# Rotary embedding for q and k: the second "swap" projection is replaced by a lane shuffle on VectorE, with the tile schedule, semaphores, weights and sine table adjusted to match

A Trainium2 kernel in raw Bass, reviewed for correctness before it was run.

## The reference

~~~python
import numpy as np
import jax
import jax.numpy as jnp
def _softmax(x, axis=-1):
    return jax.nn.softmax(x, axis=axis)
def _gelu(x):
    return jax.nn.gelu(x, approximate=True)
def _silu(x):
    return jax.nn.silu(x)
def _sigmoid(x):
    return jax.nn.sigmoid(x)
def _layernorm(x, axis=-1, eps=1e-05):
    m = jnp.mean(x, axis=axis, keepdims=True)
    v = jnp.var(x, axis=axis, keepdims=True)
    return (x - m) / jnp.sqrt(v + eps)
def _scatter_add(tgt, idx, src, axis=0):
    return tgt.at[idx].add(src)
def _segment_sum(src, seg, n):
    return jax.ops.segment_sum(src, seg, n)
kernel_name = 'mk_seq_preln_d1_jaxref_r8_5cc6df'
def setup_inputs(seed: int=0):
    np.random.seed(seed)
    _w = jnp.asarray
    def _L0_attn_setup():
        import jax, jax.numpy as jnp
        import numpy as np
        HEADS = 16
        DIM_HEAD = 64
        ROT_DIM = 32
        SCALE = DIM_HEAD ** (-0.5)
        def _rope(x):
            n = x.shape[2]
            inv_freq = 1.0 / 10000.0 ** (jnp.arange(0, ROT_DIM, 2, dtype=jnp.float32) / ROT_DIM)
            ang = jnp.arange(n, dtype=jnp.float32)[:, None] * inv_freq[None, :]
            cos, sin = (jnp.cos(ang), jnp.sin(ang))
            x_rot, x_pass = (x[..., :ROT_DIM], x[..., ROT_DIM:])
            x1 = x_rot[..., 0::2]
            x2 = x_rot[..., 1::2]
            y1 = x1 * cos - x2 * sin
            y2 = x2 * cos + x1 * sin
            y = jnp.stack([y1, y2], axis=-1).reshape(x_rot.shape)
            return jnp.concatenate([y, x_pass], axis=-1)
        key = jax.random.key(seed)
        ks = jax.random.split(key, 5)
        b, n, d = (4, 256, 128)
        inner = HEADS * DIM_HEAD
        return {'queries': jax.random.normal(ks[0], (b, n, d), jnp.float32), 'Wq': jax.random.normal(ks[1], (d, inner), jnp.float32) * d ** (-0.5), 'Wkv': jax.random.normal(ks[2], (d, 2 * inner), jnp.float32) * d ** (-0.5), 'Wout': jax.random.normal(ks[3], (inner, d), jnp.float32) * inner ** (-0.5), 'bout': jnp.zeros((d,), jnp.float32)}
    _L0_attn_in = _L0_attn_setup()
    def _L0_ffn_setup():
        import jax, jax.numpy as jnp
        import numpy as np
        D_MODEL, D_FF, RANK = (128, 512, 32)
        B, S = (4, 512)
        key = jax.random.key(seed)
        ks = jax.random.split(key, 7)
        return {'x': jax.random.normal(ks[0], (B, S, D_MODEL), dtype=jnp.float32), 'U1': jax.random.normal(ks[1], (D_MODEL, RANK), dtype=jnp.float32) * 0.02, 'V1': jax.random.normal(ks[2], (RANK, D_FF), dtype=jnp.float32) * 0.02, 'b1': jnp.zeros((D_FF,), dtype=jnp.float32), 'U2': jax.random.normal(ks[3], (D_FF, RANK), dtype=jnp.float32) * 0.02, 'V2': jax.random.normal(ks[4], (RANK, D_MODEL), dtype=jnp.float32) * 0.02, 'b2': jnp.zeros((D_MODEL,), dtype=jnp.float32)}
    _L0_ffn_in = _L0_ffn_setup()
    _d = {'L0_attn_queries': _L0_attn_in['queries'], 'L0_attn_Wq': _L0_attn_in['Wq'], 'L0_attn_Wkv': _L0_attn_in['Wkv'], 'L0_attn_Wout': _L0_attn_in['Wout'], 'L0_attn_bout': _L0_attn_in['bout'], 'L0_ffn_U1': _L0_ffn_in['U1'], 'L0_ffn_V1': _L0_ffn_in['V1'], 'L0_ffn_b1': _L0_ffn_in['b1'], 'L0_ffn_U2': _L0_ffn_in['U2'], 'L0_ffn_V2': _L0_ffn_in['V2'], 'L0_ffn_b2': _L0_ffn_in['b2']}
    _x0 = _d['L0_attn_queries']
    _d['L0_attn_queries'] = jax.random.normal(jax.random.fold_in(jax.random.key(seed), 1), (4, 1024, 128), dtype=_x0.dtype)
    del _x0
    return _d
def reference(L0_attn_queries, L0_attn_Wq, L0_attn_Wkv, L0_attn_Wout, L0_attn_bout, L0_ffn_U1, L0_ffn_V1, L0_ffn_b1, L0_ffn_U2, L0_ffn_V2, L0_ffn_b2):
    def _L0_attn_ref(queries, Wq, Wkv, Wout, bout):
        import jax, jax.numpy as jnp
        import numpy as np
        HEADS = 16
        DIM_HEAD = 64
        ROT_DIM = 32
        SCALE = DIM_HEAD ** (-0.5)
        def _rope(x):
            n = x.shape[2]
            inv_freq = 1.0 / 10000.0 ** (jnp.arange(0, ROT_DIM, 2, dtype=jnp.float32) / ROT_DIM)
            ang = jnp.arange(n, dtype=jnp.float32)[:, None] * inv_freq[None, :]
            cos, sin = (jnp.cos(ang), jnp.sin(ang))
            x_rot, x_pass = (x[..., :ROT_DIM], x[..., ROT_DIM:])
            x1 = x_rot[..., 0::2]
            x2 = x_rot[..., 1::2]
            y1 = x1 * cos - x2 * sin
            y2 = x2 * cos + x1 * sin
            y = jnp.stack([y1, y2], axis=-1).reshape(x_rot.shape)
            return jnp.concatenate([y, x_pass], axis=-1)
        b, n, _ = queries.shape
        q = queries @ Wq
        kv = queries @ Wkv
        k, v = jnp.split(kv, 2, axis=-1)
        split_heads = lambda t: t.reshape(b, n, HEADS, DIM_HEAD).transpose(0, 2, 1, 3)
        q, k, v = (split_heads(q), split_heads(k), split_heads(v))
        q, k = (_rope(q), _rope(k))
        sim = jnp.einsum('bhid,bhjd->bhij', q, k) * SCALE
        attn = jax.nn.softmax(sim, axis=-1)
        out = jnp.einsum('bhij,bhjd->bhid', attn, v)
        out = out.transpose(0, 2, 1, 3).reshape(b, n, HEADS * DIM_HEAD)
        return out @ Wout + bout
    def _L0_ffn_ref(x, U1, V1, b1, U2, V2, b2):
        import jax, jax.numpy as jnp
        import numpy as np
        D_MODEL, D_FF, RANK = (128, 512, 32)
        B, S = (4, 512)
        P = jnp.einsum('bsd,dr->bsr', x, U1)
        H = jax.nn.gelu(jnp.einsum('bsr,rf->bsf', P, V1) + b1)
        Q = jnp.einsum('bsf,fr->bsr', H, U2)
        return jnp.einsum('bsr,rd->bsd', Q, V2) + b2
    x = L0_attn_queries
    x = x + _L0_attn_ref(_layernorm(x, axis=-1), L0_attn_Wq, L0_attn_Wkv, L0_attn_Wout, L0_attn_bout)
    x = x + _L0_ffn_ref(_layernorm(x, axis=-1), L0_ffn_U1, L0_ffn_V1, L0_ffn_b1, L0_ffn_U2, L0_ffn_V2, L0_ffn_b2)
    return x
_drawn_inputs = setup_inputs
def setup_inputs(seed=0):
    import zlib
    import numpy as np
    out = dict(_drawn_inputs(seed))
    spreads = {'L0_attn_bout': (0.0, 0.1), 'L0_ffn_b1': (0.0, 0.8), 'L0_ffn_b2': (0.0, 0.336)}
    factors = {'L0_ffn_U1': 8.0, 'L0_ffn_V1': 8.0, 'L0_ffn_U2': 8.0, 'L0_ffn_V2': 8.0}
    for name, (base, spread) in spreads.items():
        noise = np.random.default_rng([zlib.crc32(name.encode()), seed]).standard_normal(out[name].shape)
        drawn = base * np.exp(spread * noise) if base else spread * noise
        out[name] = jnp.asarray(drawn.astype(out[name].dtype))
    for name, factor in factors.items():
        out[name] = (out[name] * factor).astype(out[name].dtype)
    return out
~~~

## The kernel before

This version passed the check below.

Parts that the change does not touch are left out, as marked.

~~~python
from contextlib import ExitStack
import numpy as np
import concourse.bass as bass
from concourse import mybir
from concourse.alu_op_type import AluOpType as ALU
ACT = mybir.ActivationFunctionType
AX = mybir.AxisListType.X
F32, F16, BF16 = mybir.dt.float32, mybir.dt.float16, mybir.dt.bfloat16
B, N, D = 4, 1024, 128
HEADS, DH, ROT = 16, 64, 32
FF, RANK = 512, 32
P = 128
TILES = B * N // P
KT = N // P
GH = 4
GROUPS = B * HEADS // GH
GPB = HEADS // GH
QW = 256
SLOTS = GH * N // QW
VW = 2 * DH + 1
VP = VW + 1
WSCALE = 16.0
MSCALE = 4096.0
EXP_SCALE = DH ** -0.5 / (WSCALE * WSCALE)
EPS = 1e-5
UNITS = 16
HALF = 8
FOLDS = 4
HAND = 6 * 16
PV_LAG = 5
LEAD = 24
CHUNK = 4
FC = TILES // CHUNK
EARLY = (B - 1) * KT // CHUNK
PROJ_AT = [(p // 4, p % 4) for p in range(7, 38, 2)]
PROJ = [(w, c, t) for w in "qk" for c in range(2) for t in ("rot", "swap", "pass")] + [("v", c, "v") for c in range(4)]
OUT_AT = {(4, 2): ("turn", 1, 0), (5, 2): ("turn", 1, 1), (6, 2): ("out", 1, 0), (8, 2): ("out", 1, 1),
          (12, 0): ("turn", 0, 0), (12, 2): ("turn", 0, 1), (13, 0): ("out", 0, 0), (13, 2): ("out", 0, 1)}
PRE_CHUNKS = KT // CHUNK
TURN_X0_AT = [(9, 2), (10, 0), (10, 2), (11, 0), (14, 0), (14, 2)]
APPLY_AT = [(8, 3), (9, 1), (9, 3), (10, 1), (13, 1), (13, 3)]
BIAS_AT = [(9, 3), (10, 3), (11, 1), (11, 3), (14, 1), (14, 3)]
TURN_X_AT = [(c + 2, 1) for c in range(EARLY)]
DOWN_AT = [(c + 3, 0) for c in range(EARLY)]
MAX_AT = [(3, 2), (7, 2), (11, 2), (15, 2)]
HAND_ORDER = [("qk", 3), ("v", 3), ("qk", 0), ("qk", 1), ("v", 0), ("v", 1), ("qk", 2), ("v", 2)]
# ... lines 47 to 65 left out
PRE_TILES = len(PROJ) + 2
FIRST_TILES = len(tiles_of(True, False))
MID_TILES = len(tiles_of(False, False))
assert PRE_TILES % 2 == 0 and FIRST_TILES % 2 == 0 and MID_TILES % 2 == 0
class Iteration:
# ... lines 71 to 76 left out
    def at(self, k, s):
        return [(n, t[2], t[3]) for n, t in enumerate(self.tiles) if t[:2] == (k, s)]
    def back(self, k, s, by):
        p = 4 * k + s - by
        return self.at(p // 4, p % 4) if p >= 0 else []
def build(nc, x_d, wq_d, wkv_d, wout_d, bout_d, u1_d, v1_d, b1_d, u2_d, v2_d, b2_d, rope_d, ident_d, out_d):
    with ExitStack() as ctx:
        def sb(name, shape, dt):
            return ctx.enter_context(nc.sbuf_tensor(name, shape, dt))
        def pb(name, shape, dt):
            return ctx.enter_context(nc.psum_tensor(name, shape, dt))
        def sem(name):
            return ctx.enter_context(nc.semaphore(name))
        X = sb("X", [P, TILES, D], F32)
        XT = sb("XT", [P, 2, B * N], F16)
        WQK = sb("WQK", [P, 2, 2, 3, HEADS * ROT], F16)
        WV = sb("WV", [P, 2, HEADS * DH], F16)
        WO = sb("WO", [P, HEADS * DH // P, D], F32)
        ROPE = sb("ROPE", [P, 2, N], F32)
        IDENT = sb("IDENT", [P, P], F32)
        IDENT16 = sb("IDENT16", [P, P], F16)
        BO = sb("BO", [P, D], F32)
        B2 = sb("B2", [P, D], F32)
        B1 = sb("B1", [P, FF // P], F32)
        B1R = sb("B1R", [FF // P, P], F32)
# ... lines 102 to 104 left out
        V2 = sb("V2", [2 * RANK, D], F32)
        U1P = sb("U1P", [P, 2, 3, RANK], F16)
        V1P = sb("V1P", [3 * RANK, FF], F16)
        U2P = sb("U2P", [P, FF // P, 2, RANK], F16)
        WRAW = sb("WRAW", [P, 3, HEADS * DH], F32)
        QK = sb("QK", [P, GH, 4, N], F16)
        KHH = QK[:, :, 0, :]
        KL1 = QK[:, :, 1, :]
        QHL = QK[:, :, 2, :]
        QHM = QK[:, :, 3, :]
        V = sb("V", [P, GH, KT * VP], F16)
        STAGE = sb("STAGE", [P, 4, 2, N], F16)
        KS, QS = STAGE[:, 0:2, :, :], STAGE[:, 2:4, :, :]
        VS = sb("VS", [P, GH, KT * VP], F16)
        T1 = sb("T1", [P, 512], F32)
        T2 = sb("T2", [P, 512], F32)
        YR = sb("YR", [P, 512], F32)
        PF = sb("PF", [P, 4, 1024], F32)
        PR = sb("PR", [P, 4, 1024], F16)
        OS = sb("OS", [P, 2, 2, VW], F32)
        ON = sb("ON", [P, 2, DH], F32)
        RS = sb("RS", [P, 2, 1], F32)
        MINUS_ONE = sb("MINUS_ONE", [P, 2, 1], F32)
        OG = sb("OG", [P, 2, KT, P], F32)
        OT = sb("OT", [P, N], F32)
        MS = sb("MS", [P, 2, HALF // 2, N], F16)
        MN = sb("MN", [P, 2, KT], F16)
        ST = sb("ST", [P, TILES, 6], F32)
        MV = sb("MV", [P, TILES, 2], F32)
        VE = sb("VE", [P, TILES], F32)
        MINUS_HALF = sb("MINUS_HALF", [P, TILES], F32)
        RSTD = sb("RSTD", [P, TILES], F32)
        XN = PF[:, :, :].rearrange("p a (t d) -> p (a t) d", d=D)
        XN2 = WRAW[:, :, :].rearrange("p a (t d) -> p (a t) d", d=D)
        DOWN = STAGE[:, 0:2, :, :].rearrange("p a b c -> p (a b c)")
        H = [QK[:, h, :, :].rearrange("p a b -> p (a b)").bitcast(F32) for h in range(2)]
        HR = [QK[:, 2, 2 * a:2 * a + 2, :].rearrange("p a b -> p (a b)") for a in range(2)]
        QT = QK[:, 3, :, :].rearrange("p a b -> p (a b)").bitcast(F32)
        S = [pb(f"S{n}", [P, 2, QW], F32) for n in range(2)]
        M = [pb(f"M{n}", [P, 512], F32) for n in range(2)]
        O = [pb(f"O{n}", [P, 2, 256], F32) for n in range(2)]
        T = [pb(f"TILE{n}", [P, 512], F32) for n in range(2)]
        HB = [s[:, :, :].rearrange("p a b -> p (a b)") for s in S] + [m[:, :] for m in M]
        x_in = [sem(f"x_in{b}") for b in range(B)]
        w_in, wo_in, small_in, rope_in = sem("w_in"), sem("wo_in"), sem("small_in"), sem("rope_in")
        stats, aggr, var_eps, rstd, xn_made = (sem(n) for n in ("stats", "aggr", "var_eps", "rstd", "xn_made"))
        xt_made, xt_hi, xt_lo = sem("xt_made"), sem("xt_hi"), sem("xt_lo")
        w_hi, w_lo, w_swap, set_up, bias_in = sem("w_hi"), sem("w_lo"), (sem("q_swap"), sem("k_swap")), sem("set_up"), sem("bias_in")
        tile_made = sem("tile_made")
        rot_read, rot_sum, rot_hi, rot_lo = sem("rot_read"), sem("rot_sum"), sem("rot_hi"), sem("rot_lo")
        pass_hi, pass_lo, v_hi, v_lo = sem("pass_hi"), sem("pass_lo"), sem("v_hi"), sem("v_lo")
        turned, added, max_row = sem("turned"), sem("added"), sem("max_row")
        handed = [sem(f"handed{h}") for h in range(GH)]
        v_handed = [sem(f"v_handed{h}") for h in range(GH)]
        unit_made, unit_copied, folded, max_found = (sem(n) for n in ("unit_made", "unit_copied", "folded", "max_found"))
        scored, exped, rest_made = sem("scored"), sem("exped"), sem("rest_made")
        pv_done, o_copied, o_sum, normed = sem("pv_done"), sem("o_copied"), sem("o_sum"), sem("normed")
        f_w_hi, f_w_lo, f_xn = (sem(f"f_{n}") for n in ("w_hi", "w_lo", "xn"))
        f_xt_hi, f_xt_lo, f_down_hi, f_down_lo = (sem(f"f_{n}") for n in ("xt_hi", "xt_lo", "down_hi", "down_lo"))
        f_h, f_gelu, f_rest, f_q, f_qt, f_y, f_out, f_bias = (
            sem(f"f_{n}") for n in ("h", "gelu", "rest", "q", "qt", "y", "out", "bias"))
        stored = sem("stored")
        powers_set = sem("powers_set")
        b1_turned, b1_copied = sem("b1_turned"), sem("b1_copied")
        SMALL = 10 * 16
        def wait(e, s, value):
            if not (isinstance(value, int) and value <= 0):
                e.wait_ge(s, value)
        def freed(kind, args, it):
            if kind == "proj":
                w, c, t = args
                g = it.i + 1
                if t in ("rot", "swap"):
                    return rot_read, g * 8 + ("qk".index(w) * 2 + c) * 2 + (t == "swap") + 1
                if t == "pass":
                    return pass_lo, g * 4 + "qk".index(w) * 2 + c + 1
                return v_lo, g * 4 + c + 1
            if kind == "turn_x":
                return (xt_lo, f_xt_lo)[args[0]], args[1] + 1
            if kind == "down":
                return f_down_lo, args + 1
            if kind == "max":
                return max_row, (it.i * GH + 1 + args[0]) * 2 + args[1] + 1
            chunk, half = args
            nth = (it.i * 2 - chunk) * 2 + half + 1
            return (turned if kind == "turn" else added), nth
        def before(it, n):
            if n >= 2:
# ... lines 193 to 195 left out
            return Iteration(it.i - 1).tiles[n - 2][2:], Iteration(it.i - 1)
        def rows_of(nth):
            return (nth * KT, (nth + 1) * KT) if nth < B else ((nth - B) * CHUNK, (nth - B + 1) * CHUNK)
        def normalised(phase, t):
            if phase == 0:
                return XN[:, t, :] if t < KT else XN2[:, t - KT, :]
            return XN2[:, t, :] if t < EARLY * CHUNK else XN[:, t - EARLY * CHUNK, :]
        def ln_stats(e, nth):
            if nth < B:
                e.wait_ge(x_in[nth], 16)
            for t in range(*rows_of(nth)):
                bs = e.bn_stats(ST[:, t, :], X[:, t, :])
            bs.then_inc(stats, 1)
        def ln_aggr(e, nth):
            t0, t1 = rows_of(nth)
            e.wait_ge(stats, nth + 1)
            for t in range(t0, t1):
                ba = e.bn_aggr(MV[:, t, :], ST[:, t, :])
            ba.then_inc(aggr, 1)
            e.wait_ge(aggr, nth + 1)
            e.tensor_scalar(VE[:, t0:t1], MV[:, t0:t1, 1], EPS, None, ALU.add).then_inc(var_eps, 1)
        def ln_rstd(e, nth):
            t0, t1 = rows_of(nth)
            e.wait_ge(var_eps, nth + 1)
            e.tensor_tensor(RSTD[:, t0:t1], VE[:, t0:t1], MINUS_HALF[:, t0:t1], ALU.pow).then_inc(rstd, 1)
        def ln_apply(e, phase, c):
            e.wait_ge(rstd, (B + c if phase else c * CHUNK // KT) + 1)
            for t in range(CHUNK * c, CHUNK * c + CHUNK):
                ts = e.tensor_scalar(normalised(phase, t), X[:, t, :], MV[:, t, 0:1], RSTD[:, t:t + 1],
                                     ALU.subtract, ALU.mult)
            ts.then_inc((xn_made, f_xn)[phase], 1)
        def proj_tile(e, args, g, bank):
            w, c, t = args
            gi, b = g % GPB, g // GPB
            if w == "v":
                for r in range(2):
                    rows = bass.ds(b * N + (2 * c + r) * P, P)
                    cols = bass.ds(gi * GH * DH, GH * DH)
                    for n, (xp, wp) in enumerate(((0, 0), (0, 1), (1, 0))):
                        mm = e.matmul(T[bank][:, r * 256:(r + 1) * 256], XT[:, xp, rows], WV[:, wp, cols],
                                      start=(n == 0), stop=(n == 2))
            else:
                rows, cols = bass.ds(b * N + c * 512, 512), bass.ds(gi * GH * ROT, GH * ROT)
                kind = ("rot", "swap", "pass").index(t)
                for n, (xp, wp) in enumerate(((0, 0), (0, 1), (1, 0))):
                    mm = e.matmul(T[bank][:, :], WQK[:, "qk".index(w), wp, kind, cols], XT[:, xp, rows],
                                  start=(n == 0), stop=(n == 2))
            mm.then_inc(tile_made, 1)
        def max_tile(e, head, side, half, bank):
            if half == 0:
                e.wait_ge(max_found, 2 * head + 2)
            for j in range(4):
                mm = e.matmul(T[bank][DH:DH + 1, j * P:(j + 1) * P], MN[:, side, half * 4 + j:half * 4 + j + 1],
                              IDENT16[:, :], start=True, stop=True)
            mm.then_inc(tile_made, 1)
        def turn_tile(e, chunk, half, bank):
            for j in range(4):
                mm = e.transpose(T[bank][:, j * P:(j + 1) * P], OG[:, chunk, half * 4 + j, :], IDENT[:, :])
            mm.then_inc(tile_made, 1)
        def out_tile(e, chunk, half, bank, pair):
            for j in range(4):
                q = half * 4 + j
# ... lines 258 to 295 left out
        def pe_scores(e, it, k, s):
            n, h, quarter = it.slot(k), k // 4, k % 4
            if quarter == 0 and s == 0:
                e.wait_ge(max_row, (it.i * GH + h) * 2 + 2)
            wait(e, exped, 4 * n + s - 1)
            for kk in range(2):
                keys = slice((2 * s + kk) * P, (2 * s + kk + 1) * P)
# ... lines 303 to 307 left out
        def pe_values(e, n, k, s, fills):
            qt, half, h, bank = s % 2, s // 2, (k % SLOTS) // 4, k % 2
            if s == 0:
                wait(e, o_copied, n - 1)
                if k % 4 == 0:
                    e.wait_ge(v_handed[h], 16 * (fills + 1))
# ... lines 314 to 345 left out
        def act_tile(e, kind, args, made, g, bank):
            if kind == "proj" and args[2] == "pass":
# ... lines 348 to 350 left out
                if w == "q" and c == 0:
                    for h in range(GH):
                        wait(e, handed[h], HAND * g)
                e.activation(st[:, 0, 1, c * 512:(c + 1) * 512], T[bank][:, :], ACT.Copy).then_inc(pass_hi, 1)
            elif kind == "proj" and args[2] == "v":
                c = args[1]
                e.wait_ge(tile_made, made)
                if c == 0:
                    for h in range(GH):
                        wait(e, v_handed[h], 16 * g)
                for r in range(2):
                    dst = VS[:, :, :].rearrange("p h (t v) -> p h t v", v=VP)[:, :, 2 * c + r, 0:DH]
# ... lines 363 to 365 left out
        def act_rot(e, args, g):
            w, c, _ = args
            st, nth = (QS, KS)["qk".index(w)], "qk".index(w) * 2 + c
            e.wait_ge(rot_sum, g * 4 + nth + 1)
            if nth == 0:
                for h in range(GH):
                    wait(e, handed[h], HAND * g)
            e.activation(st[:, 0, 0, c * 512:(c + 1) * 512], YR[:, :], ACT.Copy).then_inc(rot_hi, 1)
        def act_max(e, head, place, half, made, bank):
            e.wait_ge(tile_made, made)
# ... lines 376 to 388 left out
        def act_tiles(e, it, k, s):
            for n, kind, args in it.at(k, s):
                made, bank = it.tile0 + n + 1, n % 2
                if kind == "proj":
                    act_tile(e, kind, args, made, it.i + 1, bank)
                elif kind == "max":
                    if args[1] == 0:
                        wait(e, scored, (it.i * GH + 1 + args[0]) * 16 - 48)
                    act_max(e, None, (1 + args[0]) % GH, args[1], made, bank)
                elif kind == "turn_x":
                    act_turn_x(e, *args, made, bank)
                elif kind == "down":
                    act_down(e, args, made, bank)
                elif kind == "turn":
                    e.wait_ge(tile_made, made)
                    e.activation(OT[:, args[1] * 512:(args[1] + 1) * 512], T[bank][:, :], ACT.Copy).then_inc(turned, 1)
            for n, kind, args in it.back(k, s, 3):
                if kind == "proj" and args[2] == "swap":
                    act_rot(e, args, it.i + 1)
        def act_copy_out(e, n, k):
            e.wait_ge(pv_done, 2 * n + 2)
            wait(e, normed, n - 1)
            e.activation(OS[:, k % 2, :, :], O[k % 2][:, :, 0:VW], ACT.Copy).then_inc(o_copied, 1)
        def act_unit(e, u, half, place_u, bank):
            e.wait_ge(unit_made, u + 1)
            if place_u % HALF == 0:
                wait(e, max_found, half - 1)
            q, c = (place_u % HALF) // 2, place_u % 2
            e.activation(MS[:, (place_u // HALF) % 2, q, c * 512:(c + 1) * 512], bank, ACT.Copy,
                         scale=-1.0 / MSCALE).then_inc(unit_copied, 1)
        def act_slot(e, it, k):
            n = it.slot(k)
            for s in range(4):
# ... lines 422 to 429 left out
                if s % 2 == 0:
                    wait(e, pv_done, 2 * n - 3 + s // 2)
                e.activation(PF[:, (2 * k + s // 2) % 4, (s % 2) * 512:(s % 2 + 1) * 512],
                             S[s % 2][:, :, :].rearrange("p a b -> p (a b)"), ACT.Exp,
                             scale=EXP_SCALE).then_inc(exped, 1)
        def dve_tile(e, kind, args, made, g, bank):
            w, c, t = args
            nth = "qkv".index(w) * 2 + c
            cols = slice(c * 512, (c + 1) * 512)
            if t in ("rot", "swap"):
                e.wait_ge(tile_made, made)
                if t == "rot":
                    wait(e, rot_sum, g * 4 + nth)
                e.tensor_tensor((T1, T2)[t == "swap"][:, :], T[bank][:, :], ROPE[:, int(t == "swap"), cols],
                                ALU.mult).then_inc(rot_read, 1)
            elif t == "pass":
                st = (QS, KS)["qk".index(w)]
                e.wait_ge(pass_hi, g * 4 + nth + 1)
                e.tensor_tensor(st[:, 1, 1, cols], T[bank][:, :], st[:, 0, 1, cols], ALU.subtract).then_inc(pass_lo, 1)
            else:
                e.wait_ge(v_hi, g * 4 + c + 1)
                vs = VS[:, :, :].rearrange("p h (t v) -> p h t v", v=VP)
                for r in range(2):
                    src = T[bank][:, r * 256:(r + 1) * 256].rearrange("p (h d) -> p h d", d=DH)
                    tt = e.tensor_tensor(vs[:, :, 2 * c + r, DH:2 * DH], src, vs[:, :, 2 * c + r, 0:DH], ALU.subtract)
                tt.then_inc(v_lo, 1)
        def dve_tiles(e, it, k, s):
            for n, kind, args in it.back(k, s, 1):
                made, bank = it.tile0 + n + 1, n % 2
                if kind == "proj":
# ... lines 460 to 493 left out
        def split_ff_weights(e):
            e.wait_ge(small_in, SMALL)
            for r in range(3):
                e.tensor_scalar(U1P[:, 0, r, :], U1[:, :], WSCALE, None, ALU.mult).then_inc(f_w_hi, 1)
            e.tensor_scalar(V1P[:, :], V1[:, :], WSCALE, None, ALU.mult).then_inc(f_w_hi, 1)
            e.tensor_scalar(U2P[:, :, 0, :], U2[:, :, :], WSCALE, None, ALU.mult).then_inc(f_w_hi, 1)
            e.wait_ge(f_w_hi, 5)
            for r in range(3):
# ... lines 502 to 508 left out
        def dve_fold(e, half, place, part):
# ... lines 510 to 517 left out
            if part == 2:
                e.wait_ge(folded, (half + 1) * FOLDS)
                e.tensor_reduce(MN[:, (place // 2) % 2, (place % 2) * 4:(place % 2) * 4 + 4], ms[:, :, 0:w], AX,
                                ALU.min).then_inc(max_found, 1)
        def dve_rest(e, n, k, pair):
            buf = (2 * k + pair) % 4
            e.wait_ge(exped, 4 * n + 2 * pair + 2)
            e.tensor_tensor(PR[:, buf, :], PF[:, buf, :], PF[:, buf, :].bitcast(BF16)[:, 1:2048:2],
                            ALU.subtract).then_inc(rest_made, 1)
# ... lines 527 to 537 left out
                    dve_rest(e, n, k, 0)
                for part in range(3):
                    place_u = 4 * k + s + LEAD - 2 - part
                    if place_u % HALF == HALF - 1 and not (it.last and place_u >= GH * UNITS):
                        place = place_u // HALF
                        dve_fold(e, it.i * (GH * UNITS // HALF) + place, place, part)
        def rot_add(e, args, g):
            w, c, _ = args
            nth = g * 4 + "qk".index(w) * 2 + c
            e.wait_ge(rot_read, nth * 2 + 2)
            wait(e, rot_lo, nth)
            e.tensor_tensor(YR[:, :], T1[:, :], T2[:, :], ALU.add).then_inc(rot_sum, 1)
        def rot_low(e, args, g):
            w, c, _ = args
            st, nth = (QS, KS)["qk".index(w)], "qk".index(w) * 2 + c
            cols = slice(c * 512, (c + 1) * 512)
            e.wait_ge(rot_hi, g * 4 + nth + 1)
            e.tensor_tensor(st[:, 1, 0, cols], YR[:, :], st[:, 0, 0, cols], ALU.subtract).then_inc(rot_lo, 1)
        def pool_norm(e, n, k):
            h, side, q = (k % SLOTS) // 4, k % 2, (k % 4) * 2
            e.wait_ge(o_copied, n + 1)
            wait(e, normed, n)
            e.tensor_tensor(ON[:, :, :], OS[:, side, :, 0:DH], OS[:, side, :, DH:2 * DH], ALU.add).then_inc(o_sum, 1)
            e.tensor_tensor(RS[:, :, :], OS[:, side, :, 2 * DH:VW], MINUS_ONE[:, :, :], ALU.pow).then_inc(o_sum, 1)
            e.wait_ge(o_sum, 2 * n + 2)
            e.tensor_tensor(OG[:, h // 2, q:q + 2, (h % 2) * DH:(h % 2 + 1) * DH], ON[:, :, :],
                            RS[:, :, :].broadcast_to([P, 2, DH]), ALU.mult).then_inc(normed, 1)
        def pool_bias(e, phase, c):
            e.wait_ge((xn_made, f_xn)[phase], c + 1)
            xs = X[:, CHUNK * c:CHUNK * c + CHUNK, :]
            e.tensor_tensor(xs, xs, (BO, B2)[phase][:, None, :].broadcast_to([P, CHUNK, D]),
                            ALU.add).then_inc((bias_in, f_bias)[phase], 1)
        def pool_slot(e, it, k):
            for s in range(4):
                for n, kind, args in it.back(k, s, 1):
                    if kind == "proj" and args[2] == "swap":
                        rot_add(e, args, it.i + 1)
                for n, kind, args in it.back(k, s, 4):
                    if kind == "proj" and args[2] == "swap":
                        rot_low(e, args, it.i + 1)
                if s == 2 and (not it.first or k >= 2):
                    if k - 2 == 0 and not it.first:
                        e.wait_ge(*freed("turn", (0, 1), Iteration(it.i - 1)))
                    if k - 2 == 8 and not it.first:
                        e.wait_ge(*freed("turn", (1, 1), it))
                    pool_norm(e, it.slot(k - 2), k - 2)
                if it.first and s == 0 and 1 <= k < B:
                    ln_rstd(e, k)
                if it.first and (k, s) in BIAS_AT:
                    pool_bias(e, 0, PRE_CHUNKS + BIAS_AT.index((k, s)))
                if it.last and s == 0 and 1 <= k <= EARLY:
                    ln_rstd(e, B + k - 1)
                if it.last and s == 0 and 2 <= k <= EARLY + 1:
                    pool_bias(e, 1, k - 2)
        def swap_weights(e, w):
            e.wait_ge(w_lo, 2 * w + 1)
            pair = WQK[:, w, :, 0, :].rearrange("p a (n e) -> p a n e", e=2)
            swap = WQK[:, w, :, 1, :].rearrange("p a (n e) -> p a n e", e=2)
            e.tensor_scalar(swap[:, :, :, 0], pair[:, :, :, 1], -1.0, None, ALU.mult).then_inc(w_swap[w], 1)
            e.tensor_copy(swap[:, :, :, 1], pair[:, :, :, 0]).then_inc(w_swap[w], 1)
        def hand_over(sp, what, h):
            rows = slice(32 * h, 32 * h + 32)
            if what == "v":
                sp.dma_start(V[:, h, :], VS[:, h, :]).then_inc(v_handed[h], 16)
                return
            for t in range(2):
                top, low = slice(32 * t, 32 * t + 32), slice(DH + 32 * t, DH + 32 * t + 32)
                sp.dma_start(QK[top, h, 0:2, :], STAGE[rows, 0:2, t, :]).then_inc(handed[h], 16)
                sp.dma_start(QK[top, h, 2:4, :], STAGE[rows, 2:3, t, :].broadcast_to([32, 2, N])).then_inc(handed[h], 16)
                sp.dma_start(QK[low, h, 0:3:2, :], STAGE[rows, 0:4:3, t, :]).then_inc(handed[h], 16)
        def sp_iteration(sp, it):
            for what, h in HAND_ORDER:
# ... lines 610 to 615 left out
                elif h == 0:
                    sp.wait_ge(rot_lo, (it.i + 1) * 4 + 4)
                    sp.wait_ge(pass_lo, (it.i + 1) * 4 + 4)
                else:
# ... lines 620 to 627 left out
        END = GROUPS * SLOTS
# ... lines 629 to 632 left out
        def _(sp):
# ... lines 634 to 636 left out
            sp.dma_start(WRAW[:, 1:3, :], wkv_d.rearrange("p (a n) -> p a n", a=2)).then_inc(w_in, 16)
            sp.dma_start(ROPE[:, :, :], rope_d.rearrange("p (a n) -> p a n", a=2)).then_inc(rope_in, 16)
            for b in range(1, B):
                sp.dma_start(X[:, b * KT:(b + 1) * KT, :], xr[:, b * KT:(b + 1) * KT, :]).then_inc(x_in[b], 16)
            sp.dma_start(WO[:, :, :], wout_d.rearrange("(c p) n -> p c n", p=P)).then_inc(wo_in, 16)
            sp.wait_ge(rot_lo, 4)
            sp.wait_ge(pass_lo, 4)
            sp.wait_ge(set_up, 3)
            for h in range(GH):
                hand_over(sp, "qk", h)
# ... lines 647 to 656 left out
        def _(pool):
            pool.memset(MINUS_HALF[:, :], -0.5).then_inc(powers_set, 1)
            pool.memset(MINUS_ONE[:, :, :], -1.0).then_inc(powers_set, 1)
            pool.wait_ge(powers_set, 2)
            pool.memset(QK[DH:DH + 32, :, 1, :], MSCALE).then_inc(set_up, 1)
            pool.wait_ge(set_up, 1)
            pool.memset(VS[:, :, :].rearrange("p h (t v) -> p h t v", v=VP)[:, :, :, 2 * DH:VP], WSCALE).then_inc(set_up, 1)
            pool.wait_ge(set_up, 2)
            ln_rstd(pool, 0)
            pool.wait_ge(rope_in, 32)
            pool.tensor_copy(IDENT16[:, :], IDENT[:, :]).then_inc(set_up, 1)
            swap_weights(pool, 1)
            for args in PROJ:
                if args[2] == "pass":
                    rot_low(pool, args, 0)
            pool.wait_ge(small_in, SMALL)
            for c in range(PRE_CHUNKS):
                pool_bias(pool, 0, c)
            def body(e, it):
                for k in range(SLOTS):
                    pool_slot(e, it, k)
            loop(pool, body)
            pool_norm(pool, END - 2, SLOTS - 2)
            pool_norm(pool, END - 1, SLOTS - 1)
            for c in range(EARLY, FC):
                ln_rstd(pool, B + c)
# ... lines 683 to 685 left out
        def _(act):
# ... lines 687 to 690 left out
            act.dma_start(U1[:, :], u1_d).then_inc(small_in, 16)
            for r in range(3):
                act.dma_start(V1[r * RANK:(r + 1) * RANK, :], v1_d).then_inc(small_in, 16)
            act.dma_start(U2[:, :, :], u2_d.rearrange("(c p) r -> p c r", p=P)).then_inc(small_in, 16)
            for r in range(2):
                act.dma_start(V2[r * RANK:(r + 1) * RANK, :], v2_d).then_inc(small_in, 16)
            def w_part(w):
                if w < 2:
                    src = WRAW[:, w, :].rearrange("p (h d) -> p h d", d=DH)
                    for kind, d0 in ((0, 0), (2, ROT)):
                        act.activation(WQK[:, w, 0, kind, :].rearrange("p (h d) -> p h d", d=ROT),
                                       src[:, :, d0:d0 + ROT], ACT.Copy, scale=WSCALE).then_inc(w_hi, 1)
                else:
                    act.activation(WV[:, 0, :], WRAW[:, 2, :], ACT.Copy, scale=WSCALE).then_inc(w_hi, 1)
            def xt_part(c):
                act.wait_ge(xt_made, c + 1)
                act.activation(XT[:, 0, c * 512:(c + 1) * 512], S[c % 2][:, :, :].rearrange("p a b -> p (a b)"),
                               ACT.Copy).then_inc(xt_hi, 1)
            act.wait_ge(w_in, 32)
# ... lines 710 to 733 left out
            def gelu(c):
                wait(act, f_q, c - 1)
                for f in range(FF // P):
                    act.wait_ge(f_h, 4 * c + f + 1)
                    act.activation(H[c % 2][:, f * 512:(f + 1) * 512], HB[f], ACT.Gelu_apprx_tanh,
                                   bias=B1[:, f:f + 1], scale=1.0 / (WSCALE * WSCALE)).then_inc(f_gelu, 1)
            def q_copy(c):
                act.wait_ge(f_q, c + 1)
                wait(act, f_y, c - 3)
                act.activation(QT[0:2 * RANK, (c % 4) * 512:(c % 4 + 1) * 512],
                               O[c % 2][0:2 * RANK, :, :].rearrange("p a b -> p (a b)"), ACT.Copy,
# ... lines 745 to 756 left out
        def _(pe):
# ... lines 758 to 760 left out
                for j in range(CHUNK):
                    mm = pe.transpose(HB[c][:, j * P:(j + 1) * P], normalised(0, c * CHUNK + j), IDENT[:, :])
                mm.then_inc(xt_made, 1)
            pe.wait_ge(xt_lo, 2)
            pre = Iteration(-1)
            for n, args in enumerate(PROJ):
                w, c, t = args
                if w == "v":
                    pe.wait_ge(w_lo, 5)
                elif t == "swap":
                    pe.wait_ge(w_swap["qk".index(w)], 2)
                else:
                    pe.wait_ge(w_lo, 2 * "qk".index(w) + (t == "pass") + 1)
                if n >= 2:
                    pe.wait_ge(*freed("proj", PROJ[n - 2], pre))
                proj_tile(pe, args, 0, n % 2)
            pe.wait_ge(small_in, SMALL)
            pe.transpose(M[0][:, 0:FF // P], B1R[:, :], IDENT[0:FF // P, 0:FF // P]).then_inc(b1_turned, 1)
            pe.wait_ge(b1_copied, 1)
            pe.wait_ge(set_up, 3)
            for u in range(LEAD):
                if u % UNITS == 0:
                    pe.wait_ge(handed[u // UNITS], HAND)
                wait(pe, unit_copied, u - 3)
                unit = u % UNITS
                pe.matmul(HB[u % 4], QHL[:, u // UNITS, (unit // 2) * P:(unit // 2 + 1) * P],
                          KHH[:, u // UNITS, (unit % 2) * 512:(unit % 2 + 1) * 512],
                          start=True, stop=True).then_inc(unit_made, 1)
                if u == UNITS + 2:
                    for half in range(2):
                        pe.wait_ge(*freed("proj", PROJ[len(PROJ) - 2 + half], pre))
                        max_tile(pe, 0, 0, half, half)
            pe.wait_ge(unit_copied, LEAD - 2)
# ... lines 794 to 801 left out
            def up(c):
                pe.wait_ge(f_down_lo, c + 1)
                for f in range(FF // P):
                    wait(pe, f_gelu, 4 * (c - 1) + f + 1)
                    pe.matmul(HB[f], V1P[:, f * P:(f + 1) * P], DOWN[0:3 * RANK, c * 512:(c + 1) * 512],
                              start=True, stop=True).then_inc(f_h, 1)
            def down2(c):
                wait(pe, f_qt, c - 1)
                for part in range(2):
                    for f in range(FF // P):
# ... lines 812 to 861 left out
        def _(dve):
            def xt_part(c):
                dve.wait_ge(xt_hi, c + 1)
                cols = slice(c * 512, (c + 1) * 512)
                dve.tensor_tensor(XT[:, 1, cols], S[c % 2][:, :, :].rearrange("p a b -> p (a b)"), XT[:, 0, cols],
                                  ALU.subtract).then_inc(xt_lo, 1)
            ln_stats(dve, 0)
            ln_aggr(dve, 0)
            for c in range(PRE_CHUNKS):
                ln_apply(dve, 0, c)
            dve.wait_ge(w_in, 32)
            for w in range(2):
                src = WRAW[:, w, :].rearrange("p (h d) -> p h d", d=DH)
                for n, (kind, d0) in enumerate(((0, 0), (2, ROT))):
                    dve.wait_ge(w_hi, 2 * w + n + 1)
                    hi, lo = (WQK[:, w, hl, kind, :].rearrange("p (h d) -> p h d", d=ROT) for hl in range(2))
                    dve.scalar_tensor_tensor(lo, src[:, :, d0:d0 + ROT], WSCALE, hi, ALU.mult,
                                             ALU.subtract).then_inc(w_lo, 1)
            xt_part(0)
            xt_part(1)
            swap_weights(dve, 0)
            dve.wait_ge(w_hi, 5)
            dve.scalar_tensor_tensor(WV[:, 1, :], WRAW[:, 2, :], WSCALE, WV[:, 0, :], ALU.mult,
                                     ALU.subtract).then_inc(w_lo, 1)
            for n, args in enumerate(PROJ):
                dve_tile(dve, "proj", args, n + 1, 0, n % 2)
                if args[2] == "swap":
                    rot_add(dve, args, 0)
            for half in range(2):
                for part in range(3):
                    dve_fold(dve, half, half, part)
            def body(e, it):
                for k in range(SLOTS):
                    if it.first and k == 12:
                        e.wait_ge(bias_in, PRE_CHUNKS)
                        split_ff_weights(e)
                    dve_slot(e, it, k)
                if it.first:
                    e.wait_ge(bias_in, FC)
            loop(dve, body)
            dve_rest(dve, END - 1, SLOTS - 1, 1)
# ... lines 903 to 906 left out
            def rest(c):
                wait(dve, f_q, c - 1)
                for half in range(2):
                    cols = slice(half * 1024, half * 1024 + 1024)
# ... lines 911 to 935 left out
                if c == 3:
                    for late in range(EARLY, FC):
                        dve_turn_x(dve, 1, late, late % 2)
            result(FC - 2)
            result(FC - 1)
def rope_table():
    inv = np.float32(1.0) / np.float32(10000.0) ** (np.arange(0, ROT, 2, dtype=np.float32) / np.float32(ROT))
    ang = np.arange(N, dtype=np.float32)[:, None] * inv[None, :]
    both = [np.tile(np.repeat(f(ang).T, 2, axis=0), (GH, 1)) for f in (np.cos, np.sin)]
    return np.ascontiguousarray(np.concatenate(both, axis=1).astype(np.float32))
ROPE_TABLE = rope_table()
IDENTITY = np.eye(P, dtype=np.float32)
_INS = ["L0_attn_queries", "L0_attn_Wq", "L0_attn_Wkv", "L0_attn_Wout", "L0_attn_bout", "L0_ffn_U1", "L0_ffn_V1",
        "L0_ffn_b1", "L0_ffn_U2", "L0_ffn_V2", "L0_ffn_b2"]
def kernel(**inputs):
    import concourse.bacc as bacc
    from concourse.bass_utils import run_bass_kernel_spmd
    nc = bacc.Bacc("TRN2", target_bir_lowering=False, num_devices=1)
    arrays = {f"in_{n}": np.ascontiguousarray(inputs[n]) for n in _INS}
    arrays["in_rope"], arrays["in_ident"] = ROPE_TABLE, IDENTITY
    args = [nc.dram_tensor(n, a.shape, mybir.dt.from_np(a.dtype), kind="ExternalInput").ap() for n, a in arrays.items()]
    args.append(nc.dram_tensor("out", (B, N, D), F32, kind="ExternalOutput").ap())
# ... lines 958 to 961 left out
~~~

## The change

The change drops the separate projection through pair-swapped weights. Each rotary tile is now projected once: VectorE multiplies it by the cosine table, exchanges adjacent partitions with a stream shuffle, and multiplies the result by a sine table whose even rows carry the minus sign. This removes four of the sixteen projection tiles per group, a third of `WQK`, and the weight-swapping setup. The remaining twelve tiles move into a subset of the old positions, and the add, high-part and low-part steps shift to match.

~~~diff
--- before.py
+++ after.py
@@ -31,10 +31,10 @@
 LEAD = 24
 CHUNK = 4
 FC = TILES // CHUNK
 EARLY = (B - 1) * KT // CHUNK
-PROJ_AT = [(p // 4, p % 4) for p in range(7, 38, 2)]
-PROJ = [(w, c, t) for w in "qk" for c in range(2) for t in ("rot", "swap", "pass")] + [("v", c, "v") for c in range(4)]
+PROJ_AT = [(p // 4, p % 4) for p in (7, 9, 11, 13, 17, 19, 21, 23, 27, 29, 33, 35)]
+PROJ = [(w, c, t) for w in "qk" for c in range(2) for t in ("rot", "pass")] + [("v", c, "v") for c in range(4)]
 OUT_AT = {(4, 2): ("turn", 1, 0), (5, 2): ("turn", 1, 1), (6, 2): ("out", 1, 0), (8, 2): ("out", 1, 1),
           (12, 0): ("turn", 0, 0), (12, 2): ("turn", 0, 1), (13, 0): ("out", 0, 0), (13, 2): ("out", 0, 1)}
 PRE_CHUNKS = KT // CHUNK
 TURN_X0_AT = [(9, 2), (10, 0), (10, 2), (11, 0), (14, 0), (14, 2)]
@@ -88,9 +88,9 @@
         def sem(name):
             return ctx.enter_context(nc.semaphore(name))
         X = sb("X", [P, TILES, D], F32)
         XT = sb("XT", [P, 2, B * N], F16)
-        WQK = sb("WQK", [P, 2, 2, 3, HEADS * ROT], F16)
+        WQK = sb("WQK", [P, 2, 2, 2, HEADS * ROT], F16)
         WV = sb("WV", [P, 2, HEADS * DH], F16)
         WO = sb("WO", [P, HEADS * DH // P, D], F32)
         ROPE = sb("ROPE", [P, 2, N], F32)
         IDENT = sb("IDENT", [P, P], F32)
@@ -148,11 +148,11 @@
         x_in = [sem(f"x_in{b}") for b in range(B)]
         w_in, wo_in, small_in, rope_in = sem("w_in"), sem("wo_in"), sem("small_in"), sem("rope_in")
         stats, aggr, var_eps, rstd, xn_made = (sem(n) for n in ("stats", "aggr", "var_eps", "rstd", "xn_made"))
         xt_made, xt_hi, xt_lo = sem("xt_made"), sem("xt_hi"), sem("xt_lo")
-        w_hi, w_lo, w_swap, set_up, bias_in = sem("w_hi"), sem("w_lo"), (sem("q_swap"), sem("k_swap")), sem("set_up"), sem("bias_in")
+        w_hi, w_lo, set_up, bias_in = sem("w_hi"), sem("w_lo"), sem("set_up"), sem("bias_in")
         tile_made = sem("tile_made")
-        rot_read, rot_sum, rot_hi, rot_lo = sem("rot_read"), sem("rot_sum"), sem("rot_hi"), sem("rot_lo")
+        rot_read, rot_parts, rot_sum, rot_hi, rot_lo = (sem(f"rot_{n}") for n in ("read", "parts", "sum", "hi", "lo"))
         pass_hi, pass_lo, v_hi, v_lo = sem("pass_hi"), sem("pass_lo"), sem("v_hi"), sem("v_lo")
         turned, added, max_row = sem("turned"), sem("added"), sem("max_row")
         handed = [sem(f"handed{h}") for h in range(GH)]
         v_handed = [sem(f"v_handed{h}") for h in range(GH)]
@@ -173,10 +173,10 @@
         def freed(kind, args, it):
             if kind == "proj":
                 w, c, t = args
                 g = it.i + 1
-                if t in ("rot", "swap"):
-                    return rot_read, g * 8 + ("qk".index(w) * 2 + c) * 2 + (t == "swap") + 1
+                if t == "rot":
+                    return rot_read, g * 4 + "qk".index(w) * 2 + c + 1
                 if t == "pass":
                     return pass_lo, g * 4 + "qk".index(w) * 2 + c + 1
                 return v_lo, g * 4 + c + 1
             if kind == "turn_x":
@@ -235,9 +235,9 @@
                         mm = e.matmul(T[bank][:, r * 256:(r + 1) * 256], XT[:, xp, rows], WV[:, wp, cols],
                                       start=(n == 0), stop=(n == 2))
             else:
                 rows, cols = bass.ds(b * N + c * 512, 512), bass.ds(gi * GH * ROT, GH * ROT)
-                kind = ("rot", "swap", "pass").index(t)
+                kind = ("rot", "pass").index(t)
                 for n, (xp, wp) in enumerate(((0, 0), (0, 1), (1, 0))):
                     mm = e.matmul(T[bank][:, :], WQK[:, "qk".index(w), wp, kind, cols], XT[:, xp, rows],
                                   start=(n == 0), stop=(n == 2))
             mm.then_inc(tile_made, 1)
@@ -401,10 +401,10 @@
                     act_down(e, args, made, bank)
                 elif kind == "turn":
                     e.wait_ge(tile_made, made)
                     e.activation(OT[:, args[1] * 512:(args[1] + 1) * 512], T[bank][:, :], ACT.Copy).then_inc(turned, 1)
-            for n, kind, args in it.back(k, s, 3):
-                if kind == "proj" and args[2] == "swap":
+            for n, kind, args in it.back(k, s, 4):
+                if kind == "proj" and args[2] == "rot":
                     act_rot(e, args, it.i + 1)
         def act_copy_out(e, n, k):
             e.wait_ge(pv_done, 2 * n + 2)
             wait(e, normed, n - 1)
@@ -435,14 +435,15 @@
         def dve_tile(e, kind, args, made, g, bank):
             w, c, t = args
             nth = "qkv".index(w) * 2 + c
             cols = slice(c * 512, (c + 1) * 512)
-            if t in ("rot", "swap"):
+            if t == "rot":
                 e.wait_ge(tile_made, made)
-                if t == "rot":
-                    wait(e, rot_sum, g * 4 + nth)
-                e.tensor_tensor((T1, T2)[t == "swap"][:, :], T[bank][:, :], ROPE[:, int(t == "swap"), cols],
-                                ALU.mult).then_inc(rot_read, 1)
+                wait(e, rot_sum, g * 4 + nth)
+                e.tensor_tensor(T1[:, :], T[bank][:, :], ROPE[:, 0, cols], ALU.mult)
+                e.stream_shuffle(T2[:, :], T[bank][:, :], [lane ^ 1 for lane in range(32)]).then_inc(rot_read, 1)
+                e.wait_ge(rot_read, g * 4 + nth + 1)
+                e.tensor_tensor(T2[:, :], T2[:, :], ROPE[:, 1, cols], ALU.mult).then_inc(rot_parts, 1)
             elif t == "pass":
                 st = (QS, KS)["qk".index(w)]
                 e.wait_ge(pass_hi, g * 4 + nth + 1)
                 e.tensor_tensor(st[:, 1, 1, cols], T[bank][:, :], st[:, 0, 1, cols], ALU.subtract).then_inc(pass_lo, 1)
@@ -543,9 +544,9 @@
                         dve_fold(e, it.i * (GH * UNITS // HALF) + place, place, part)
         def rot_add(e, args, g):
             w, c, _ = args
             nth = g * 4 + "qk".index(w) * 2 + c
-            e.wait_ge(rot_read, nth * 2 + 2)
+            e.wait_ge(rot_parts, nth + 1)
             wait(e, rot_lo, nth)
             e.tensor_tensor(YR[:, :], T1[:, :], T2[:, :], ALU.add).then_inc(rot_sum, 1)
         def rot_low(e, args, g):
             w, c, _ = args
@@ -568,13 +569,13 @@
             e.tensor_tensor(xs, xs, (BO, B2)[phase][:, None, :].broadcast_to([P, CHUNK, D]),
                             ALU.add).then_inc((bias_in, f_bias)[phase], 1)
         def pool_slot(e, it, k):
             for s in range(4):
-                for n, kind, args in it.back(k, s, 1):
-                    if kind == "proj" and args[2] == "swap":
+                for n, kind, args in it.back(k, s, 2):
+                    if kind == "proj" and args[2] == "rot":
                         rot_add(e, args, it.i + 1)
-                for n, kind, args in it.back(k, s, 4):
-                    if kind == "proj" and args[2] == "swap":
+                for n, kind, args in it.back(k, s, 5):
+                    if kind == "proj" and args[2] == "rot":
                         rot_low(e, args, it.i + 1)
                 if s == 2 and (not it.first or k >= 2):
                     if k - 2 == 0 and not it.first:
                         e.wait_ge(*freed("turn", (0, 1), Iteration(it.i - 1)))
@@ -588,14 +589,8 @@
                 if it.last and s == 0 and 1 <= k <= EARLY:
                     ln_rstd(e, B + k - 1)
                 if it.last and s == 0 and 2 <= k <= EARLY + 1:
                     pool_bias(e, 1, k - 2)
-        def swap_weights(e, w):
-            e.wait_ge(w_lo, 2 * w + 1)
-            pair = WQK[:, w, :, 0, :].rearrange("p a (n e) -> p a n e", e=2)
-            swap = WQK[:, w, :, 1, :].rearrange("p a (n e) -> p a n e", e=2)
-            e.tensor_scalar(swap[:, :, :, 0], pair[:, :, :, 1], -1.0, None, ALU.mult).then_inc(w_swap[w], 1)
-            e.tensor_copy(swap[:, :, :, 1], pair[:, :, :, 0]).then_inc(w_swap[w], 1)
         def hand_over(sp, what, h):
             rows = slice(32 * h, 32 * h + 32)
             if what == "v":
                 sp.dma_start(V[:, h, :], VS[:, h, :]).then_inc(v_handed[h], 16)
@@ -664,9 +659,8 @@
             pool.wait_ge(set_up, 2)
             ln_rstd(pool, 0)
             pool.wait_ge(rope_in, 32)
             pool.tensor_copy(IDENT16[:, :], IDENT[:, :]).then_inc(set_up, 1)
-            swap_weights(pool, 1)
             for args in PROJ:
                 if args[2] == "pass":
                     rot_low(pool, args, 0)
             pool.wait_ge(small_in, SMALL)
@@ -696,9 +690,9 @@
                 act.dma_start(V2[r * RANK:(r + 1) * RANK, :], v2_d).then_inc(small_in, 16)
             def w_part(w):
                 if w < 2:
                     src = WRAW[:, w, :].rearrange("p (h d) -> p h d", d=DH)
-                    for kind, d0 in ((0, 0), (2, ROT)):
+                    for kind, d0 in ((0, 0), (1, ROT)):
                         act.activation(WQK[:, w, 0, kind, :].rearrange("p (h d) -> p h d", d=ROT),
                                        src[:, :, d0:d0 + ROT], ACT.Copy, scale=WSCALE).then_inc(w_hi, 1)
                 else:
                     act.activation(WV[:, 0, :], WRAW[:, 2, :], ACT.Copy, scale=WSCALE).then_inc(w_hi, 1)
@@ -766,10 +760,8 @@
             for n, args in enumerate(PROJ):
                 w, c, t = args
                 if w == "v":
                     pe.wait_ge(w_lo, 5)
-                elif t == "swap":
-                    pe.wait_ge(w_swap["qk".index(w)], 2)
                 else:
                     pe.wait_ge(w_lo, 2 * "qk".index(w) + (t == "pass") + 1)
                 if n >= 2:
                     pe.wait_ge(*freed("proj", PROJ[n - 2], pre))
@@ -871,22 +863,21 @@
                 ln_apply(dve, 0, c)
             dve.wait_ge(w_in, 32)
             for w in range(2):
                 src = WRAW[:, w, :].rearrange("p (h d) -> p h d", d=DH)
-                for n, (kind, d0) in enumerate(((0, 0), (2, ROT))):
+                for n, (kind, d0) in enumerate(((0, 0), (1, ROT))):
                     dve.wait_ge(w_hi, 2 * w + n + 1)
                     hi, lo = (WQK[:, w, hl, kind, :].rearrange("p (h d) -> p h d", d=ROT) for hl in range(2))
                     dve.scalar_tensor_tensor(lo, src[:, :, d0:d0 + ROT], WSCALE, hi, ALU.mult,
                                              ALU.subtract).then_inc(w_lo, 1)
             xt_part(0)
             xt_part(1)
-            swap_weights(dve, 0)
             dve.wait_ge(w_hi, 5)
             dve.scalar_tensor_tensor(WV[:, 1, :], WRAW[:, 2, :], WSCALE, WV[:, 0, :], ALU.mult,
                                      ALU.subtract).then_inc(w_lo, 1)
             for n, args in enumerate(PROJ):
                 dve_tile(dve, "proj", args, n + 1, 0, n % 2)
-                if args[2] == "swap":
+                if args[2] == "rot":
                     rot_add(dve, args, 0)
             for half in range(2):
                 for part in range(3):
                     dve_fold(dve, half, half, part)
@@ -941,8 +932,9 @@
 def rope_table():
     inv = np.float32(1.0) / np.float32(10000.0) ** (np.arange(0, ROT, 2, dtype=np.float32) / np.float32(ROT))
     ang = np.arange(N, dtype=np.float32)[:, None] * inv[None, :]
     both = [np.tile(np.repeat(f(ang).T, 2, axis=0), (GH, 1)) for f in (np.cos, np.sin)]
+    both[1][0::2] *= np.float32(-1.0)
     return np.ascontiguousarray(np.concatenate(both, axis=1).astype(np.float32))
 ROPE_TABLE = rope_table()
 IDENTITY = np.eye(P, dtype=np.float32)
 _INS = ["L0_attn_queries", "L0_attn_Wq", "L0_attn_Wkv", "L0_attn_Wout", "L0_attn_bout", "L0_ffn_U1", "L0_ffn_V1",
~~~

## The check

The check is the build for the chip, then a run in the instruction-level simulator with its race detector on. The run must end, and the outputs must be finite and agree with the reference within bounds. The ways it can end:

A. it passes
B. a data race: two accesses to the same memory (SBUF, PSUM or DRAM) that nothing orders, a PSUM bank conflict among them
C. a semaphore race: a wait that different increments can meet, or an increment or clear that is not ordered with a wait and can change what the wait sees
D. deadlock or hang: instructions wait on each other for ever, whether the build finds the cycle, the simulator stops, or the run times out
E. NaN or inf turns up in an output or on the way
F. wrong values: finite, but they differ from the reference by more than the check allows
G. a read of memory that was never written or still holds another tile's data, or an access out of bounds
H. the build refuses the kernel: no space, an operand or instruction that the hardware rules do not allow, or a check of the builder such as low-precision accumulation
I. the chip stops the program with an error

## The review, before the run

**Rotation algebra.** A rot tile holds 4 heads × 32 rotary dims on partitions, so each head fills one 32-partition group. The mask `[lane ^ 1 for lane in range(32)]` exchanges the members of each pair. It is its own inverse, so source-versus-destination mask convention cannot matter. `both[1][0::2] *= np.float32(-1.0)` makes even rows x1·cos − x2·sin and odd rows x2·cos + x1·sin, as the reference does. The sign formerly sat in the swapped weights and is applied exactly once. The shuffled values are the fp32 PSUM values, so precision does not drop.

**T1 and T2.** VectorE writes both after `wait(e, rot_sum, g * 4 + nth)`, so the previous add has finished reading them. The shuffle into `T2` is followed by `e.wait_ge(rot_read, g * 4 + nth + 1)` before the in-place multiply, which covers the same-engine read after write. `T1` has no increment of its own, but the later `rot_parts` increment on the same in-order engine covers it. `ln_apply` and the v branch already rely on that.

**PSUM banks.** Both reads of `T[bank]` come no later than the instruction that increments `rot_read`. `freed` now returns `g * 4 + idx + 1`, which matches one increment per rot tile and four per group. ScalarE does not read rot tiles. The three-operation sequence releases the bank before the last multiply, and that multiply touches only SBUF.

**Counts.** `rot_parts` gets four increments per group, and `rot_add` waits for `nth + 1`, where nth includes `g * 4`. `rot_sum`, `rot_hi`, `rot_lo` and `pass_lo` stay at four per group, so the SP handover waits remain right. `PROJ` has 12 entries and `PROJ_AT` has 12. `PRE_TILES`, `FIRST_TILES` and `MID_TILES` each fall by four, so the parity asserts and the bank alternation across iterations hold. `PRE_TILES` is 14, and the prelude max tiles still land on banks 0 and 1.

**Schedule.** Rot tiles sit at 7, 11, 17 and 21.
- VectorE handles them at 8, 12, 18, 22.
- Pool adds at 9, 13, 19, 23.
- ScalarE makes the high part at 11, 15, 21, 25.
- Pool makes the low part at 12, 16, 22, 26.

Each add follows the previous low part (13 after 12, 19 after 16, 23 after 22). Each VectorE rot follows the previous add. The positions are a subset of the old ones, so bank pressure falls. A max tile behind a pass tile (13, then 14) has the same shape as the old 29, then 30.

The q pass now waits on `handed` at position 9 instead of 11. The head 3 handover it needs depends on scores from the previous iteration, so no cycle forms. The v tiles start at 27 instead of 31. Head 3's v handover depends on value products ending near position 4.

**Prelude.** VectorE does `rot_add` after each rot tile and Pool does `rot_low` at each pass entry. The new rot, pass order lets every wait be met: `rot_add` 1 needs `rot_lo` 1, which needs `rot_hi` 1, which needs `rot_sum` 1. ScalarE's prelude loop is not shown. It must call `act_rot` on something other than "swap"; Pool's use of "pass" suggests it does.

**Weights.** Index 1 is now "pass" in `w_part`, in the VectorE low-part loop and in `proj_tile`. `w_lo` waits of 1, 2, 3, 4, 5 match the order of production. No reader of `w_swap` remains in the visible code.

**Instruction legality.** The Trainium skill's page "VectorE: DVE Perf Modes" lists `STREAM_SHUFFLE` for fp32 and for PSUM operands at 1×, so a PSUM fp32 source is plausible. Routing stays inside each quadrant with 128 active partitions. Both operands are fp32, [128, 512], and start at partition 0.

**Least trusted place.** The `stream_shuffle` call deserves the least trust, for its builder rules and simulator support on a PSUM source. The unseen ScalarE prelude comes next.

Chances: A 84%, B 3%, C 1%, D 4%, E 1%, F 3%, G 1%, H 3%, I 0%.

Forecast: A

## The result

The version passed the check.

## Which parts matter

Each of these was run through the same check:

- the change without its part at lines 405 to 547 (from `for n, kind, args in it.back(k, s, 3):`) of the kernel before: deadlocked ("DeadlockException: Deadlock detected! / simulate(): machine quiescent with 29 timeline(s) still parked — deadlock: /   core 0 I-244: parked on SemWait { wait: SyncWait { sync_type: semaphore, id: 124, ant_name: Some("rot_hi"), wait_mode: sem_ge_imm, wait_value: Some(1), wait_reg: None }, receive_overhead_ns: 35 }")

## Why

**The group as a whole.** One run drops the change's edits to `act_tiles`, `dve_tile` and `rot_add` and keeps the rest. It deadlocks, with a wait for `rot_hi` to reach 1 among the parked ones. The code gives the route:
- In the setup section VectorE runs `dve_tile` for the first `PROJ` entry. The old branch increments `rot_read` once.
- The kept line `if args[2] == "rot":` then calls `rot_add`, whose old wait is `nth * 2 + 2`, that is 2.
- The next `rot_read` increment belongs to the third `PROJ` entry, later in VectorE's own code. VectorE is both waiter and holder.
- So `rot_sum` stays 0. `act_rot` waits for it before it can increment `rot_hi`, and the first `rot_low` waits for `rot_hi` ≥ 1.

Only the last wait is in the printed message; the rest is read from the code. The run drops three edits together, so it does not rank them.

**Counts.** The change makes one `rot_read` and one `rot_parts` increment per rot tile, four of each per group. `freed` asks for `g * 4 + "qk".index(w) * 2 + c + 1`, and `rot_add` asks for `nth + 1`. Keeping the old `g * 8` rule would demand increments that no longer come (not run).

**PSUM release.** Two VectorE instructions read `T[bank]`, and `rot_read` sits on the later one, the shuffle. The cosine multiply is ahead of it in the same engine's order. Had the increment been put on the first read, the PE could refill the bank while the shuffle still read it (not run).

**T1 and T2.** `e.wait_ge(rot_read, g * 4 + nth + 1)` puts the finished shuffle before the multiply that reads `T2`. `rot_add` waits for `rot_parts`, the last of the three steps, so both parts are complete. `wait(e, rot_sum, g * 4 + nth)` keeps the next tile off `T1` and `T2` until the previous add is done. Without the middle wait the multiply could read stale `T2`: the Trainium skill's page "VectorE: DVE Perf Modes" says the drain between two operations does not make a same-engine read after write safe (not run).

**Step positions.** Rot tiles stand at 7, 11, 17 and 21. Pool adds two steps later and makes the low part five steps later. The next add waits for the previous low part, and both are in Pool's queue, so the low part must come first there. The tightest spacing is 4: low part at 12, next add at 13. With a spacing of 3 the two would share a step, and `pool_slot` writes the add ahead of the low part, so Pool would wait on itself (not run).

**Values.** Each head's 32 rotary rows fill one aligned group of 32 partitions, so `lane ^ 1` swaps exactly the pair members and stays within the head. The mask is its own inverse. The minus sign moves from the deleted swapped weights to the even rows of the sine table. Negating odd rows, or leaving the sign out, would give finite wrong values (not run).

**Not settled.** ScalarE's setup loop, part of SP's handover code and the tile builder are left out above. The pass shows that they fit the new `PROJ` and that the builder and the simulator accept a shuffle with a PSUM source. It does not show how much slack the earlier pass tiles leave.

## On a chip

A simulator pass leaves open whether the chip's shuffle of an fp32 PSUM tile over 128 partitions routes lanes as the simulator does. The Trainium skill's page "VectorE: DVE Perf Modes" gives a rate for `STREAM_SHUFFLE` with PSUM operands, which suggests the form exists; no chip run of this kernel is shown.

## The review in hindsight

The forecast was right. The deciding step was to follow one rot tile through VectorE, Pool, ScalarE and Pool with actual positions, "Each add follows the previous low part (13 after 12, 19 after 16, 23 after 22)", together with the recount of `rot_read` and `rot_parts`. The remark that `lane ^ 1` is its own inverse closed the question of mask direction, whichever way the instruction reads its mask.

On ScalarE's setup loop the review reasoned that it cannot select "swap" tiles. The diff leaves that loop alone and the version passes, which agrees: with no `act_rot` call there, `rot_hi` would stay at 0 and Pool's first `rot_low` would never proceed.

One statement, like the one on head 3's v handover, went further than the printed code: "The head 3 handover it needs depends on scores from the previous iteration, so no cycle forms." The waits in front of that handover are partly left out. The pass shows that no cycle forms; the stated reason stays an inference.

## What to carry to other kernels

When one producer step replaces two, recount every wait on its semaphore: the increments per unit, the rule that frees the bank and the consumer's threshold must change together. The run with one group of these edits left out hung. Where one engine holds both a wait and the step that satisfies it, put real positions on both and check which comes first in that engine's code. When one VectorE instruction reads what the previous one wrote, look for a semaphore wait or an explicit drain between them, because the automatic drain after each operation does not make the read safe.
